# Retiming of planned stages around the end of the V phase: score evacuation, attention reduction and the first low-half split of gathered rows

A Trainium2 kernel in raw Bass, reviewed for correctness before it was run.

## The reference

~~~python
import numpy as np
import jax
import jax.numpy as jnp
def _softmax(x, axis=-1):
    return jax.nn.softmax(x, axis=axis)
def _gelu(x):
    return jax.nn.gelu(x, approximate=True)
def _silu(x):
    return jax.nn.silu(x)
def _sigmoid(x):
    return jax.nn.sigmoid(x)
def _layernorm(x, axis=-1, eps=1e-05):
    m = jnp.mean(x, axis=axis, keepdims=True)
    v = jnp.var(x, axis=axis, keepdims=True)
    return (x - m) / jnp.sqrt(v + eps)
def _scatter_add(tgt, idx, src, axis=0):
    return tgt.at[idx].add(src)
def _segment_sum(src, seg, n):
    return jax.ops.segment_sum(src, seg, n)
kernel_name = 'mk_xattn_ffn_d1_seqx_r2_4e2d91'
def setup_inputs(seed: int=0):
    np.random.seed(seed)
    _w = jnp.asarray
    def _rec_inputs():
        import jax
        import jax.numpy as jnp
        _rk = jax.random.key(seed)
        x = -0.000125 + 0.9999 * jax.random.normal(jax.random.fold_in(_rk, 1), (8, 512, 2048), jnp.float32)
        _lenS = 512 - jax.random.randint(jax.random.fold_in(_rk, 7), (8,), 0, max(1, 512 // 4) + 1, jnp.int32)
        _lenS2 = 512 - jax.random.randint(jax.random.fold_in(_rk, 8), (8,), 0, max(1, 512 // 4) + 1, jnp.int32)
        _ctx_4096P = jax.random.normal(jax.random.fold_in(_rk, 11), (8, 16, 2048), jnp.float32)
        _ctx_4096c = jax.random.dirichlet(jax.random.fold_in(_rk, 511), 0.3 * jnp.ones((16,), jnp.float32), (8, 512))
        _ctx_4096t = jnp.einsum('bsk,bkd->bsd', _ctx_4096c, _ctx_4096P)
        _ctx_4096t = _ctx_4096t * jax.lax.rsqrt(jnp.mean(jnp.square(_ctx_4096t)) + 1e-12) * 0.953939
        ctx_4096 = -1.52775e-05 + 0.999936 * (_ctx_4096t + 0.3 * jax.random.normal(jax.random.fold_in(_rk, 611), (8, 512, 2048), jnp.float32))
        return (x, ctx_4096)
    x, ctx_4096 = _rec_inputs()
    def _L0_xattn_setup():
        import jax, jax.numpy as jnp
        import numpy as np
        B, C, D = (8, 512, 2048)
        GROUPS = 8
        ATTN_SCALE = 1.0
        RESID = 1.0
        EPS = 1e-05
        key = jax.random.key(seed)
        ks = jax.random.split(key, 9)
        s = 1.0 / np.sqrt(C)
        return {'inp_q': jax.random.normal(ks[0], (B, C, D), jnp.float32), 'inp_k': jax.random.normal(ks[1], (B, C, D), jnp.float32), 'inp_v': jax.random.normal(ks[2], (B, C, D), jnp.float32), 'Wt': jax.random.normal(ks[3], (C, C), jnp.float32) * s, 'Wp': jax.random.normal(ks[4], (C, C), jnp.float32) * s, 'Wg': jax.random.normal(ks[5], (C, C), jnp.float32) * s, 'Wz': jax.random.normal(ks[6], (C, C // GROUPS), jnp.float32) * s, 'gn_w': jax.random.normal(ks[7], (C,), jnp.float32), 'gn_b': jax.random.normal(ks[8], (C,), jnp.float32)}
    _L0_xattn_all = _L0_xattn_setup()
    _L0_xattn_in = {k: v for k, v in _L0_xattn_all.items() if k in ('Wt', 'Wp', 'Wg', 'Wz', 'gn_w', 'gn_b')}
    del _L0_xattn_all
    def _L0_ffn_setup():
        import jax, jax.numpy as jnp
        import numpy as np
        B, L, H, Dh, M = (4, 1024, 16, 128, 512)
        D = H * Dh
        key = jax.random.key(seed)
        kx, ku, kd, kp = jax.random.split(key, 4)
        x = jax.random.normal(kx, (B, L, D), dtype=jnp.float32)
        up = jax.random.normal(ku, (H, Dh, M), dtype=jnp.float32)
        down = jax.random.normal(kd, (H, M, Dh), dtype=jnp.float32)
        perm = jax.random.permutation(kp, D)
        return {'x': x, 'up': up, 'down': down, 'perm': perm}
    _L0_ffn_all = _L0_ffn_setup()
    _L0_ffn_in = {k: v for k, v in _L0_ffn_all.items() if k in ('up', 'down', 'perm')}
    del _L0_ffn_all
    return {'x': x, 'ctx_4096': ctx_4096, 'L0_xattn_Wt': _L0_xattn_in['Wt'], 'L0_xattn_Wp': _L0_xattn_in['Wp'], 'L0_xattn_Wg': _L0_xattn_in['Wg'], 'L0_xattn_Wz': _L0_xattn_in['Wz'], 'L0_xattn_gn_w': _L0_xattn_in['gn_w'], 'L0_xattn_gn_b': _L0_xattn_in['gn_b'], 'L0_ffn_up': _L0_ffn_in['up'], 'L0_ffn_down': _L0_ffn_in['down'], 'L0_ffn_perm': _L0_ffn_in['perm']}
def reference(x, ctx_4096, L0_xattn_Wt, L0_xattn_Wp, L0_xattn_Wg, L0_xattn_Wz, L0_xattn_gn_w, L0_xattn_gn_b, L0_ffn_up, L0_ffn_down, L0_ffn_perm):
    import jax
    import jax.numpy as jnp
    def _L0_xattn_ref(inp_q, inp_k, inp_v, Wt, Wp, Wg, Wz, gn_w, gn_b):
        import jax, jax.numpy as jnp
        import numpy as np
        B, C, D = (8, 512, 2048)
        GROUPS = 8
        ATTN_SCALE = 1.0
        RESID = 1.0
        EPS = 1e-05
        residual = inp_v * RESID
        t = jnp.einsum('oc,bcd->bod', Wt, inp_v)
        p = jnp.einsum('oc,bcd->bod', Wp, inp_q)
        g = jnp.einsum('oc,bcd->bod', Wg, inp_k)
        b, c, d = t.shape
        cg = c // GROUPS
        tg = t.reshape(b, GROUPS, cg * d)
        pg = p.reshape(b, GROUPS, cg * d)
        gg = g.reshape(b, GROUPS, cg * d)
        att = jnp.sum(pg * gg, axis=-1, keepdims=True) * ATTN_SCALE
        x = (att * tg).reshape(b, c, d)
        xg = x.reshape(b, GROUPS, cg, d)
        Wzg = Wz.reshape(GROUPS, cg, cg)
        y = jnp.einsum('goi,bgid->bgod', Wzg, xg).reshape(b, c, d)
        yg = y.reshape(b, GROUPS, cg * d)
        mu = jnp.mean(yg, axis=-1, keepdims=True)
        var = jnp.var(yg, axis=-1, keepdims=True)
        yn = ((yg - mu) * jax.lax.rsqrt(var + EPS)).reshape(b, c, d)
        return yn * gn_w[None, :, None] + gn_b[None, :, None] + residual
    def _L0_ffn_ref(x, up, down, perm):
        import jax, jax.numpy as jnp
        import numpy as np
        B, L, H, Dh, M = (4, 1024, 16, 128, 512)
        D = H * Dh
        b, l, Dm = x.shape
        h, d = (up.shape[0], up.shape[1])
        unperm = jnp.argsort(perm)
        t = x.reshape(b * l, Dm)
        t = t[:, perm]
        t = t.reshape(b * l, h, d)
        t = jnp.einsum('bhd,hdm->bhm', t, up)
        t = jax.nn.gelu(t, approximate=False)
        t = jnp.einsum('bhm,hmd->bhd', t, down)
        t = t.reshape(b * l, h * d)
        t = t[:, unperm]
        out = t.reshape(b, l, Dm)
        return out
    x = x + _L0_xattn_ref(_layernorm(x, axis=-1), ctx_4096, ctx_4096, L0_xattn_Wt, L0_xattn_Wp, L0_xattn_Wg, L0_xattn_Wz, L0_xattn_gn_w, L0_xattn_gn_b)
    x = x + _L0_ffn_ref(_layernorm(x, axis=-1), L0_ffn_up, L0_ffn_down, L0_ffn_perm)
    return x
_drawn_inputs = setup_inputs
def setup_inputs(seed=0):
    import zlib
    import numpy as np
    out = dict(_drawn_inputs(seed))
    spreads = {}
    factors = {'L0_xattn_gn_b': 8.0}
    for name, (base, spread) in spreads.items():
        noise = np.random.default_rng([zlib.crc32(name.encode()), seed]).standard_normal(out[name].shape)
        drawn = base * np.exp(spread * noise) if base else spread * noise
        out[name] = jnp.asarray(drawn.astype(out[name].dtype))
    for name, factor in factors.items():
        out[name] = (out[name] * factor).astype(out[name].dtype)
    return out
~~~

## The kernel before

This version passed the check below.

Parts that the change does not touch are left out, as marked.

~~~python
from collections import Counter, defaultdict
from contextlib import ExitStack
import concourse.bass as bass
from concourse import mybir
F32 = mybir.dt.float32
F32R = mybir.dt.float32r
I32 = mybir.dt.int32
U32 = mybir.dt.uint32
ALU = mybir.AluOpType
ACT = mybir.ActivationFunctionType
AXIS = mybir.AxisListType
B = 8
C = 512
D = 2048
P = 128
NT = C // P
W = 512
NQ = D // W
ND = D // P
NM = 4
EPS = 1e-5
NRAW = 3
NFB = 6
TURN = [(15.9, 19.0, 22.3, 25.5)] + [(13.5, 17.7, 22.8, 30.65)] + [(13.5, 17.7, 22.2, 27.8)] + [(13.5, 18.8, 22.6, 27.8)] * 4
SBT = 5
CJ = 4
UPS = (0, 2, 3)
LOCAL = 3
STAGE = {(0, 0): (0, 1), (0, 1): (2, 3), (1, 0): (4, 5), (1, 1): (0, 1)}
S_EARLY = ([(-1 + 0.2 * dt, 0.5 + 0.2 * dt) for dt in range(4)],
           [(2.0, 2.5), (2.25, 2.75), (3.0, 3.25), (3.5, 3.75)])
S_LOAD = (-13, -10, -7, -2.8, -1, 3.2, 4.8, 6.8)
YHEADS = {1: (8, 9), 2: (4, 5, 6, 7)}
S_FIRST = ((-5.9, -4.9, -3.9, -2.9), (-9.9, -7.9, -5.9, -3.9))
S_LATE = {4: 2.55, 5: 2.8, 6: 3.3, 7: 4.4}
# ... lines 36 to 64 left out
def plan():
# ... lines 66 to 170 left out
    def s_fix(i, c1):
# ... lines 172 to 174 left out
        order.append(("s_fix", i, c1))
    def s_evh(i, c1):
        if c1 == 0:
            free["sev", i] = take(("R", 0, 0), ("R", 0, 1))
        t = n.up("sevh", i, c1)
        give(t, ("PP", c1 // 2, c1 % 2))
        order.append(("s_evh", i, c1))
    def s_evl(i, c1):
        t = n.up("sevl", i, c1)
        give(t, ("PP", c1 // 2, c1 % 2))
        if c1 == NT - 1:
            give(t, ("rs1",))
        order.append(("s_evl", i, c1))
    def y_mm(i, q, ot):
        free["y", i, q, ot] = take(("PP", 2 + ot // 2, ot % 2))
# ... lines 190 to 227 left out
    def v_mm(i, ot):
# ... lines 229 to 234 left out
        order.append(("v_mm", i, ot))
    def v_att(i, ot):
        if ot == 0:
            free["att", i] = take(("att",))
        t = n.up("att", i, ot)
        give(t, ("PP", ot // 2, ot % 2))
        if ot == blocks(i) - 1:
            give(t, *([("HX",)] if i > LOCAL else [("raw", slot["wg", i])] if i else [("SM", 0), ("SM", 1)]))
        order.append(("v_att", i, ot))
    def load_ab(r):
        free["ab", r] = take(*[("FB", k) for k in range(2, 6)])
# ... lines 246 to 376 left out
            if i < B - 1:
                fb, sm = [("FB", k) for k in range(4)], [("SM", k) for k in range(2)]
                slot["tb", i, q] = sm if i == 0 and q % 2 else fb
            else:
                slot["tb", i, q] = [("raw", ring("raw", NRAW))]
            free["tb", i, q] = take(*slot["tb", i, q])
        t = n.up("tr", i, q, ct)
        give(t, ("Z", q, ct))
        order.append(("turn", i, q, ct))
    def store_x(i, q):
        give(n.dma("xg", i, q, sem=f"xg{q}", count=4), *slot["tb", i, q])
        order.append(("store_x", i, q))
    def raw_w(h):
        for i in YHEADS:
            if h in YHEADS[i]:
                return [("raw", slot["c", i, 1 + YHEADS[i].index(h) // 2])]
        k = 2 * (h % 2)
        return [("FB", k), ("FB", k + 1)]
    def load_raw(h):
        sem = f"rh{h}" if h in YHEADS[1] + YHEADS[2] else f"rw{h % 2}"
        free["rw", h] = take(*raw_w(h))
        n.dma("rw", h, sem=sem, count=2)
        slot["rw", h] = raw_w(h)[0], sem
        order.append(("load_raw", h))
    def w_hi(h):
        k = h % 2
        free["wsp", h] = take(("WW", k, 0), ("WW", k, 1))
        give(n.up("whi", h), *raw_w(h))
        order.append(("w_hi", h))
    def w_lo(h):
        give(n.up("wlo", h), *raw_w(h))
        order.append(("w_lo", h))
    def keep_w(h):
        give(n.dma("wk", h, sem=f"wk{h % 2}"), ("WW", h % 2, 0), ("WW", h % 2, 1))
        order.append(("keep_w", h))
    def weights(w, j):
        return ("R", parts(1)[1], w - 2) if w in (2, 3) else ("WW", w % 2, j)
    def load_w(w, h, j):
        free["w", w, j] = free["w", w, 0] if w in (2, 3) and j else take(weights(w, j))
        n.dma("w", w, j, sem=f"w{w if w in (2, 3) else w % 2}{j}")
        order.append(("load_w", w, h, j))
    def gather(f, b, h, k):
        slot["fb", f] = k
        free["g", f] = take(("FB", k))
        n.dma("g", f, sem=f"fb{k}")
        order.append(("gather", f, b, h))
    def g_hi(f, b):
        free["ghi", f] = take(("G", f % 2))
        n.up("ghi", f)
        order.append(("g_hi", f, b))
    def g_lo(f, b):
        n.up("glo", f)
        order.append(("g_lo", f, b))
    def resid(f, b):
        n.up("rmul", f)
        give(n.up("radd", f), ("SM", b % 2))
        order.append(("resid", f, b))
    def up_mm(f, p, k, w):
        slot["up", f, p] = k
        free["up", f, p] = take(*banks(k))
        t = n.up("up", f, p)
        give(t, weights(w, 0))
        if p:
            give(t, ("G", f % 2))
        order.append(("up_mm", f, p, w))
    def gelu(f, p, kk, i):
        s = kk % 3
        buf = ("HX",) if s == 2 else ("R", parts(i)[0], s)
        slot["h", f, p] = buf
        free["h", f, p] = take(buf)
        n.up("hhi", f, p)
        n.up("gelu", f, p)
        order.append(("gelu", f, p))
    def h_lo(f, p):
        give(n.up("hlo", f, p), *banks(slot["up", f, p]))
        order.append(("h_lo", f, p))
    def dn_mm(f, p, w):
        if p == 0:
            free["dn", f] = take(("PP", 1, f % 2))
        t = n.up("dn", f, p)
        give(t, slot["h", f, p], weights(w, 1))
        order.append(("dn_mm", f, p, w))
    def add_r(f):
        give(n.up("rr", f), ("PP", 1, f % 2))
        order.append(("add_r", f))
    def scatter(f, b, h):
        k = slot["fb", f]
        give(n.dma("sc", f, sem=f"sc{k}"), ("FB", k))
        order.append(("scatter", f, b, h))
    def constants():
        n.up("half", 0)
        n.up("half", 1)
        for k in range(4):
            n.up("avg", k)
        n.up("zero", 0)
        n.up("zero", 1)
        n.up("bd0")
        order.append(("constants",))
    def load_setup():
        n.dma("wt")
        for g in range(2 * NT):
            n.dma("wz", g)
        for what in ("perm", "gw", "gb"):
            n.dma(what)
        order.append(("load_setup",))
    def load_wp():
        k = slot["wp"] = ring("raw", NRAW)
        free["wp"] = take(("raw", k))
        n.dma("wp", sem=f"raw{k}")
        order.append(("load_wp",))
    def wp_hi():
        give(n.up("wph"), ("raw", slot["wp"]))
        order.append(("wp_hi",))
    def wp_lo():
        give(n.up("wpl"), ("raw", slot["wp"]))
        order.append(("wp_lo",))
    def keep_wp():
        give(n.dma("wpk", count=2), ("HX",), ("G", 0), ("G", 1))
        order.append(("keep_wp",))
    def fold_mm():
        for pr in range(2):
            t = n.up("wc", pr)
        for q in range(NQ):
            for ct in range(NT):
                give(t, ("Z", q, ct))
        order.append(("fold_mm",))
    def fold_hi(pr):
        n.up("wch", pr)
        order.append(("fold_hi", pr))
    def fold_lo(pr):
        give(n.up("wcl", pr), *banks(2 + pr))
        order.append(("fold_lo", pr))
    put(-20, constants)
    put(3.2, load_setup)
    put(5.3, load_wp)
    put(8.0, wp_hi)
    put(8.1, wp_lo)
    put(21.5, keep_wp)
    put(9.5, fold_mm)
    for pr in range(2):
        put(10.5 + 0.1 * pr, fold_hi, pr)
        put(10.7 + 0.1 * pr, fold_lo, pr)
    for k, h in enumerate((10, 11, 12, 13, 14, 15, 0, 1, 2, 3)):
        t = 17 + 1.8 * k
        put(t, load_raw, h)
        put(t + 3.3, w_hi, h)
        put(t + 3.4, w_lo, h)
        put(t + 3.5, keep_w, h)
    base = [0, 36, 88, 156] + [223 + 66 * k for k in range(B - 4)]
    f = 0
    w = 0
    w_used = {}
    kept = []
    for i in range(B):
        s0 = base[i]
        nb = blocks(i)
        local = i >= LOCAL
        y0, v0, f0 = s0 + 16, s0 + 32, s0 + 32 + nb
        first = i == 0
        late = 1.0 if i == 1 else 0
        for k, h in enumerate(YHEADS.get(i, ())):
            put(y0 + (3.6, 5.6)[k // 2] + late, load_raw, h)
            put(y0 + 8.0 + 1.8 * k + late, w_hi, h)
            put(y0 + 8.1 + 1.8 * k + late, w_lo, h)
            put(y0 + 8.2 + 1.8 * k + late if k < len(YHEADS[i]) - 2 else f0 - 2.5, keep_w, h)
        for j in range(8):
            put(s0 + (-9 if (i, j) == (2, 2) else S_LOAD[j] if i > 1 else (-14, -10, -8)[j] if i and j < 3 else 2 * j - (5 if i or j else 10)), load_s, i, j)
        for dt in range(ND):
            t = s0 + (dt - 2.6 if i < 2 else S_FIRST[i > 2][dt] if dt < 4 else S_LATE.get(dt, dt - 2.6))
            put(t, s_hi, i, dt)
            put(t + 0.2, s_lo, i, dt)
            for c1 in range(NT):
                whole = i < 2 or dt > 3
                put(s0 + (dt + 0.08 * c1 if whole else S_EARLY[c1 // 2][dt][c1 % 2]), s_hh, i, dt, c1)
                put(s0 + (dt + 0.34 + 0.16 * c1 if whole else S_EARLY[c1 // 2][dt][c1 % 2]), s_mm, i, dt, c1)
        for q in range(NQ):
            for ct in range(NT):
                t = s0 + 6 + 2.1 * ct + 0.4 * q + (1.9 if ct == 3 else 0)
                t = 10.4 + 1.4 * ct + 0.22 * q if first else s0 + 11 + 2.1 * ct + 0.5 * q if i == 1 else t
                put(t, bn_x, i, ct, q)
        if first:
            for ct in range(NT):
                put(5.4 + 1.7 * ct, load_x, i, ct)
        put(y0 + 2.2 + late, aggr_x, i)
        put(y0 + (2.3 + late if i else 8), root_x, i)
        for q, t in enumerate((s0 + 9, s0 + 11, s0 + 13, y0 + 1.5 + late)):
            put(t, load_c, i, q)
        put(s0 + 12.6 if i > LOCAL else y0 + (12.4 if 0 < i < 3 else 4.2), load_wg, i)
        for q, t in enumerate((y0 - 3, y0 + 0.4, y0 + 4.3, y0 + 8.3)):
            put(t, y_hi, i, q)
            put(y0 + 9.15 if i > LOCAL and q == 3 else t + 0.2, y_lo, i, q)
        for q, t in enumerate((y0 - 1, y0 + 1.2, y0 + 2.6, y0 + 4.6)):
            for ct in range(NT):
                put(t + 0.25 * ct + late, row_c, i, q, ct)
                put(y0 - 1.5 + 2.4 * q + 0.5 * ct + 2 * late, add_c, i, q, ct)
        put(y0 + 5.8 + late, sum_c, i)
        put(y0 + 5.9 + late, store_sum, i)
        put(y0 + (7.1 if local else 7.6 + late), spread_sum, i)
        for c1 in range(NT):
            put(y0 + 10.0 + 0.55 * c1 if local else y0 + 11.3 + (0.6 if i < 2 else 0) + 0.6 * c1, s_fix, i, c1)
            put(y0 + 10.25 + 0.55 * c1 if local else y0 + 11.5 + (0.6 if i < 2 else 0) + 0.6 * c1, s_evh, i, c1)
            put(y0 + 10.9 + 0.55 * c1 if local else y0 + 12.2 + (0.6 if i < 2 else 0) + 0.6 * c1, s_evl, i, c1)
            for g in sums(i) if local else ():
                put(y0 + ((13.0, 14.2, 15.3, 16.6) if i == LOCAL else (12.7, 14.2, 15.7, 17.15))[c1] + 0.1 * g, s_dot, i, c1, g)
        if local:
            put(y0 + (17.2 if i == LOCAL else 17.7), dot_sum, i)
            for j, t in enumerate((6.2, 9.0) if i == LOCAL else (4.4, 6.2, 9.3, 13.2)):
                put(y0 + t, load_m, i, j)
        if i == LOCAL:
            put(f0 + 4, keep_wg)
        if i in (LOCAL, LOCAL + 1):
            r = i - LOCAL
            put(s0 + 1.2, load_ab, r)
            put(s0 + 4.0, ab_hi, r)
            put(s0 + 4.3, ab_lo, r)
            for e in range(2):
                put(s0 + 8.85 + 1.2 * e, m_mm, r, e)
                for pr in range(2):
                    t = s0 + 9.25 + 1.2 * (e + pr * e) + 0.05 * pr
                    put(t, m_ev, r, e, pr)
                    put(t + 0.4, store_m, r, e, pr)
        for q in range(NQ):
            for ot in range(NT):
                put(y0 + 4 * q + ot, y_mm, i, q, ot)
            for pr in range(2):
                t = y0 + 4 * q + 2 * pr + (3 if (i, q, pr) == (2, 3, 0) else 2)
                put(t, y_ev, i, q, pr)
                for e in range(2):
                    put(t + 0.6 + 0.5 * e, bn_y, i, q, 2 * pr + e)
        if i:
            put(s0 + 12.5 if i > LOCAL else y0 + 1, load_wph, i)
            put(y0 + 12.1, load_wpl, i)
        for ot in range(nb):
            put(v0 + ot + (0.5 if i and ot == nb - 1 else 0), v_mm, i, ot)
            put(v0 + ot + ((1.4 if i else 0.5) if ot == nb - 1 else 0.95), v_att, i, ot)
        put(v0 + nb - 0.6, aggr_y, i)
        later = 0 < i < B - 1
        gs0 = f0 + (3.9 if later else 0)
        put(gs0 + 1.2, g_mean_mm, i)
        put(gs0 + 1.25, g_mean, i)
        put(gs0 + (2.5 if later else 2.3), g_var_mm, i)
        put(gs0 + (2.55 if later else 2.35), g_var_a, i)
        put(gs0 + (2.6 if later else 2.4), g_root, i)
        put(gs0 + (3.9 if first or later else 5.25), g_var_b, i)
        last = i == B - 1
        for k in range(8):
            ct, hf = k // 2, k % 2
            t = f0 + 5 + 0.8 * k if first else f0 + 3.25 + 2 * (k + 2) if last else base[i + 1] - 0.3 + 0.95 * k
            put(t, x1_piece, i, ct, hf)
            put(t + (1.2 if last else 0.9), square_x1, i, ct, hf)
            if hf and not last:
                put(t + 0.1, load_x, i + 1, ct)
        put(gs0 + (4.1 if first or later else 5.26), mean_x1, i)
        e = f0 + 12 if first else f0 + 22.8 if last else base[i + 1] + 8.6
        put(e, sum_sq, i)
        put(e + 0.1, root_x1, i)
        put(e + 0.9, shift_x1, i)
        put(e + 1.8, turn_sd, i)
        put(e + 1.9, store_sd, i)
        put(f0 + 43 if last else f0 + 29.5 if i == 0 else e + 5, spread_sd, i)
        for ct in range(NT):
            for half in range(2 if last else 0):
                put(e + 1.1 + 1.5 * (4 * half + ct), xln2, i, ct, half)
            if not last:
                put(e + 1.1 + (0.6 if first else 0.9) * ct, xln2, i, ct)
        for q in range(NQ):
            t = base[i + 1] + TURN[i][q] if not last else e + (6.2, 8.9, 12.1, 14.7)[q]
            for ct in range(NT):
                put(t + (0.6 if last else 0.08 if (i, q) == (1, 3) else 0.25) * ct, turn, i, q, ct)
            put(t + 3 if last else base[i + 1] + (32 if i == 1 else 28.8 if i >= LOCAL - 1 else 28.3) if q == NQ - 1 else t + 1.3, store_x, i, q)
        ws = units(i)
        gs = [(b, h, x) for x, (h, bs) in enumerate(ws) for b in bs]
        if 1 < i < B - 1:
            gs[1], gs[2] = gs[2], gs[1]
        end = len(gs)
        for g, (b, h, x) in enumerate(gs):
            lead = f0 + 2 * g
            tg = max(lead - 6.5, v0 - 1)
            if i == 1 and g < 3:
                tg = v0 - 3.6 + 0.1 * g
            elif g == 0:
                tg = y0 + 7.9 if i == 2 else v0 - 3
            elif 1 < i < B - 1 and g == 1:
                tg = y0 + 13.3 if i == 2 else v0 - 2.2
            put(tg, gather, f, b, h, (g + (4 if i > 1 else 0)) % NFB)
            put(lead - (2.45 if g else 3.9 if i == 2 else 3.0), g_hi, f, b)
            put(lead - (2.1 if g else 3.7 if i == 2 else 1.7 if i > LOCAL else 2.8), g_lo, f, b)
            put(lead - 2.05, resid, f, b)
            for p in range(2):
                kk = 2 * g + p
                left = 2 * end - kk
                tu = f0 + (kk - 1 if kk else -1)
                td = f0 + kk + 1.5
                if left < 3:
                    td = f0 + 2 * end + (-0.5 * left if last else (1.5, 0)[left - 1])
                put(tu, up_mm, f, p, UPS[(kk - 2 * end) % 3], w + x)
                put(tu + 0.6, gelu, f, p, kk, i)
                put(tu + 1.2, h_lo, f, p)
                put(td, dn_mm, f, p, w + x)
                w_used[w + x] = (tu + 0.55, td + 0.55)
            put(td + 0.45, add_r, f)
            put(td + 0.6, scatter, f, b, h)
            f += 1
        for x, (h, bs) in enumerate(ws):
            for j in range(2):
                if x < 2 and i < 3:
                    kept.append((w + x, j, h))
                    continue
                if w + x in (2, 3):
                    t = f0 + 0.1 + 0.02 * (2 * x + j)
                else:
                    t = w_used[{4: 0, 5: 1, 6: 4, 7: 5}.get(w + x, w + x - 2)][j]
                t = max(t, (s0 + 2 if i > LOCAL else y0 + 7) + 2 * x) if x < 2 else t
                put(t, load_w, w + x, h, j)
        w += len(ws)
    for t, _, stage, a in sorted(tasks, key=lambda t: t[:2]):
        stage(*a)
    for x, j, h in kept:
        at["w", x, j] = at["wlo", h]
    return order, at, free, slot, n.n
class Passed:
    def __init__(self, engine, sems):
        self.engine, self.sems, self.seen = engine, sems, {}
    def wait_ge(self, sem, value):
        if self.seen.get(sem, 0) < value:
            self.seen[sem] = value
            self.engine.wait_ge(self.sems[sem], value)
def build(nc, *args):
    with ExitStack() as ctx:
        build_in(nc, ctx, *args)
def build_in(nc, ctx, x, cx, xT, cT, Wt, WpT, Wg, WpS, WgS, WzT, gnw, gnb, up, down, perm, outs):
    def sb(name, shape, dt=F32):
        return ctx.enter_context(nc.sbuf_tensor(name, shape, dt))
    def f32(ap):
        return ap.bitcast(F32)
    order, at, free, slot, total = plan()
    S = {name: ctx.enter_context(nc.semaphore("s_" + name)) for name in total}
    PP = [ctx.enter_context(nc.psum_tensor(f"PP{k}", [P, 2, 512], F32)) for k in range(4)]
    X = sb("X", [P, NT, D])
    Z = sb("Z", [P, NT, D])
    R = [sb(f"R{k}", [P, 8, 512], F32R) for k in range(3)]
    HX = sb("HX", [P, 4, 512], F32R)
    RAW = [sb(f"RAW{k}", [P, 4, 512]) for k in range(NRAW)]
    WC = sb("WC", [P, 2, NT, C], F32R)
    WW = [sb(f"WW{k}", [P, 4, 512], F32R) for k in range(2)]
    GG = sb("GG", [P, 4, 512], F32R)
    G = [GG[:, 2 * k:2 * k + 2, :] for k in range(2)]
    FB = sb("FB", [P, NFB, 512])
    SMM = sb("SMM", [P, 4, 512])
    SM = [SMM[:, 2 * k:2 * k + 2, :].rearrange("p a n -> p (a n)").rearrange("p (r k c) -> p k r c", r=4, k=2)
          for k in range(2)]
    avg = sb("avg", [P, P])
    every = sb("every", [P, P])
    dot = sb("dot", [P, 4, NT])
    dotj = sb("dotj", [P, 4, NT])
    ag = sb("ag", [P, 4])
    perm_sb = sb("perm_sb", [P, ND], I32)
    gw = sb("gw", [P, NT])
    gb = sb("gb", [P, NT])
    half = sb("half", [P, 2, NT])
    bn1 = sb("bn1", [P, NT, NQ * 6])
    bny = sb("bny", [P, NT, NQ * 6])
    mv1 = sb("mv1", [P, NT, 2])
    mvy = sb("mvy", [P, NT, 2])
    sq = sb("sq", [P, NT, 2])
    vr = sb("vr", [P, NT])
    nm1 = sb("nm1", [P, 2, NT])
    ve = sb("ve", [P, 3, NT])
    rs = sb("rs", [P, 3, NT])
    nmu = sb("nmu", [P, NT])
    nm2 = sb("nm2", [P, NT])
    sxc = sb("sxc", [P, NT, NQ])
    scol = sb("scol", [P, NT])
    colc = sb("colc", [P, 32])
    rowc = sb("rowc", [P, 32])
    cold = sb("cold", [P, 32])
    rowd = sb("rowd", [P, 32])
    sd = cold[:, 0:2 * NT].rearrange("p (k t) -> p k t", k=2)
    am = sb("am", [P, 2, NT])
    gm = sb("gm", [P, 2, NT])
    sm = sb("sm", [P, 6, NT])
    bc = sb("bc", [P, NT])
    xg_d = [nc.dram_tensor(f"xg_scratch{b}", [D, C], F32, kind="Internal") for b in range(B)]
    w_d = nc.dram_tensor("w_scratch", [ND, P, 4, 512], F32, kind="Internal")
    m_d = nc.dram_tensor("m_scratch", [NT, P, 4, C], F32, kind="Internal")
    wg_d = nc.dram_tensor("wg_scratch", [P, 4, 256], F32, kind="Internal")
    wp_d = nc.dram_tensor("wp_scratch", [P, 8, 512], F32, kind="Internal")
    vs_d = nc.dram_tensor("vs_scratch", [B, C], F32, kind="Internal")
    vq_d = nc.dram_tensor("vq_scratch", [B, 4, 2, P], F32, kind="Internal")
    def cols(k):
        return slice(k * W, (k + 1) * W)
    def part(k):
        return slice(k * P, (k + 1) * P)
    def raw_tile(h):
        name, k = slot["rw", h][0]
        return FB[:, k:k + 2, :] if name == "FB" else RAW[k][:, 2 * (h % 2):2 * (h % 2) + 2, :]
    def s_bank(c1):
        return PP[c1 // 2][:, c1 % 2, :]
    def s_tile(i, dt, lo):
        u, h = slot["half", i, dt]
        return R[u][:, 4 * h + 2 * lo:4 * h + 2 * lo + 2, :]
    def s_raw(i, dt):
        return RAW[slot["s", i, dt // 2]][:].rearrange("p (w t) c -> p w t c", w=2)[:, :, dt % 2, :]
    def h_tile(f, p, lo):
        name, *k = slot["h", f, p]
        if name == "HX":
            return HX[:, 2 * lo:2 * lo + 2, :]
        return R[k[0]][:, 4 * k[1] + 2 * lo:4 * k[1] + 2 * lo + 2, :]
    def rows_of(f):
        return FB[:, slot["fb", f], :]
    def w_tile(w):
        return R[2][:, 4 * (w - 2):4 * (w - 2) + 4, :] if w in (2, 3) else WW[w % 2]
    def wpl_unit(i):
        return R[2 if i % 2 else 1] if i else GG
    def wg_tile(i, ot):
        if i > LOCAL:
            return f32(HX[:, 2 * ot:2 * ot + 2, 256:512])
        return (RAW[slot["wg", i]] if i else SMM)[:, ot, :].rearrange("p (s o) -> p s o", s=2)
    def m_part(i, c1, g):
        if i == LOCAL:
            return RAW[slot["m", i, c1 // 2]][:, 2 * (c1 % 2) + g - 2, :]
        return RAW[slot["m", i, c1]][:, g, :]
    def g_bank(i):
        return PP[3][:, 1, :] if i == 0 else PP[1][:, 1, :]
    def tb_tile(i, q):
        name, k = slot["tb", i, q][0]
        t = FB[:, 0:4, :] if name == "FB" else SMM[:] if name == "SM" else RAW[k][:]
        return t.rearrange("p a n -> p (a n)").rearrange("p (b c r) -> p b c r", b=16, c=4)
    def tb_part(i, q, r):
        return tb_tile(i, q)[32 * r:32 * r + 32].rearrange("j b c r -> j b (c r)")
    def xg_rows(i, q, r):
        return xg_d[i][cols(q), part(r)].rearrange("(b j) c -> j b c", j=32)
    def perm_of(h):
        return bass.IndirectOffsetOnAxis(ap=perm_sb[:, h:h + 1].bitcast(U32), axis=0)
    def tensor(eng):
        pe = Passed(eng, S)
        for stage, *a in order:
            if stage == "fold_mm":
                pe.wait_ge(*at["wt",])
                pe.wait_ge(*at["wz", 7])
                for ct in range(NT):
                    for ot in range(NT):
                        t = eng.matmul(PP[2 + ct // 2][:, ct % 2, part(ot)], Z[:, ot, part(ct)],
                                       Z[:, 0, 1024 + ot * P:1024 + (ot + 1) * P], start=True, stop=True)
                    if ct % 2:
                        t.then_inc(S["wc"], 1)
            elif stage == "s_hh":
                i, dt, c1 = a
                pe.wait_ge(*at["shi", i, dt])
                if dt == 0:
                    for t in free["sb", i, c1]:
                        pe.wait_ge(*t)
                hi = s_tile(i, dt, 0)
                eng.matmul(s_bank(c1), hi[:, 0, part(c1)], hi[:, 1, :], start=(dt == 0), stop=False)
            elif stage == "s_mm":
                i, dt, c1 = a
                pe.wait_ge(*at["slo", i, dt])
                hi, lo = s_tile(i, dt, 0), s_tile(i, dt, 1)
                eng.matmul(s_bank(c1), lo[:, 0, part(c1)], hi[:, 1, :], start=False, stop=False)
                eng.matmul(s_bank(c1), hi[:, 0, part(c1)], lo[:, 1, :], start=False,
                           stop=(dt == ND - 1)).then_inc(S["smm"], 1)
            elif stage == "y_mm":
                i, q, ot = a
                for t in free["y", i, q, ot]:
                    pe.wait_ge(*t)
                pe.wait_ge(*at["wch", 1])
                pe.wait_ge(*at["wcl", 1])
                pe.wait_ge(*at["yhi", i, q])
                u = R[slot["y", i, q]]
                for l in range(2):
                    for ct in range(NT):
                        eng.matmul(PP[2 + ot // 2][:, ot % 2, :], WC[:, l, ct, part(ot)], u[:, ct, :],
                                   start=(l == 0 and ct == 0), stop=False)
                pe.wait_ge(*at["ylo", i, q])
                for ct in range(NT):
                    t = eng.matmul(PP[2 + ot // 2][:, ot % 2, :], WC[:, 0, ct, part(ot)], u[:, 4 + ct, :],
                                   start=False, stop=(ct == NT - 1))
                t.then_inc(S["ymm"], 1)
            elif stage == "v_mm":
                i, ot = a
                for t in free["v", i, ot]:
                    pe.wait_ge(*t)
                pe.wait_ge(*(at["wphl", i] if i else at["wph",]))
                pe.wait_ge(*at["sevh", i, NT - 1])
                for j, l in enumerate((HX, wpl_unit(i))):
                    if j:
                        pe.wait_ge(*(at["wpll", i] if i else at["wpl",]))
# ... lines 864 to 930 left out
    def scalar(eng):
        act = Passed(eng, S)
        for stage, *a in order:
# ... lines 934 to 975 left out
            elif stage == "y_ev":
# ... lines 977 to 980 left out
                eng.copy(Z[:, 2 * pr:2 * pr + 2, cols(q)], PP[2 + pr][:]).then_inc(S["yev"], 1)
            elif stage == "s_evh":
                i, c1 = a
                act.wait_ge(*at["sfix", i, c1])
# ... lines 985 to 1029 left out
    def vector(eng):
        dve = Passed(eng, S)
        for stage, *a in order:
# ... lines 1033 to 1124 left out
            elif stage == "s_fix":
# ... lines 1126 to 1130 left out
                eng.scalar_tensor_tensor(out=bank, in0=FB[:, SBT, :],
                                         scalar=nmu[:, c1:c1 + 1], in1=bank, op0=ALU.mult,
                                         op1=ALU.add).then_inc(S["sfix"], 1)
            elif stage == "s_evl":
                i, c1 = a
                dve.wait_ge(*at["sevh", i, c1])
# ... lines 1137 to 1143 left out
            elif stage == "aggr_y":
# ... lines 1145 to 1153 left out
                eng.tensor_copy(am[:, 1, :], mvy[:, :, 0]).then_inc(S["mvy"], 1)
            elif stage == "v_att":
                i, ot = a
                dve.wait_ge(*at["vmm", i, ot])
# ... lines 1158 to 1250 left out
            elif stage == "turn":
# ... lines 1252 to 1256 left out
                eng.transpose(tb_tile(i, q)[:, :, ct, :],
                              Z[:, ct, cols(q)].rearrange("p (b j) -> p b j", j=32)).then_inc(S["tr"], 1)
            elif stage == "g_lo":
                f, b = a
                dve.wait_ge(*at["ghi", f])
# ... lines 1262 to 1364 left out
    def sync(eng):
        sp = Passed(eng, S)
        for stage, *a in order:
# ... lines 1368 to 1419 left out
            elif stage == "load_wg":
# ... lines 1421 to 1430 left out
                for t in free["wg", a[0]]:
                    sp.wait_ge(*t)
                nb = blocks(a[0])
                eng.dma_start(RAW[k][:, 0:nb, :], Wg[0:nb * P, :].rearrange("(t p) o -> p t o", p=P)).then_inc(
                    S[f"raw{k}"], 16)
            elif stage == "keep_wg":
# ... lines 1437 to 1519 left out
def kernel(x, ctx_4096, L0_xattn_Wt, L0_xattn_Wp, L0_xattn_Wg, L0_xattn_Wz, L0_xattn_gn_w, L0_xattn_gn_b,
# ... lines 1521 to 1537 left out
    for name, a in ins.items():
        a = np.ascontiguousarray(a)
        arrays["in_" + name] = a
        args.append(nc.dram_tensor("in_" + name, a.shape, mybir.dt.from_np(a.dtype), kind="ExternalInput").ap())
    args.append([nc.dram_tensor(f"out_{b}", (2048, 512), F32, kind="ExternalOutput").ap() for b in range(8)])
# ... lines 1543 to 1548 left out
~~~

## The change

The kernel orders every engine's work by planned times, and the plan derives its semaphore waits from the same order. This change moves the last score-bank evacuation of batch `LOCAL` slightly later. For the batches after it, the last `v_att` now sits just ahead of `aggr_y`, and the first `g_lo` moves earlier. The aim is to have the attention factor ready sooner and to remove bubbles on the vector engine at the hand-over to the FFN phase.

~~~diff
--- before.py
+++ after.py
@@ -573,10 +573,10 @@
         put(y0 + 5.9 + late, store_sum, i)
         put(y0 + (7.1 if local else 7.6 + late), spread_sum, i)
         for c1 in range(NT):
             put(y0 + 10.0 + 0.55 * c1 if local else y0 + 11.3 + (0.6 if i < 2 else 0) + 0.6 * c1, s_fix, i, c1)
-            put(y0 + 10.25 + 0.55 * c1 if local else y0 + 11.5 + (0.6 if i < 2 else 0) + 0.6 * c1, s_evh, i, c1)
-            put(y0 + 10.9 + 0.55 * c1 if local else y0 + 12.2 + (0.6 if i < 2 else 0) + 0.6 * c1, s_evl, i, c1)
+            put(y0 + 10.25 + 0.55 * c1 + (0.2 if (i, c1) == (LOCAL, 3) else 0) if local else y0 + 11.5 + (0.6 if i < 2 else 0) + 0.6 * c1, s_evh, i, c1)
+            put(y0 + 10.9 + 0.55 * c1 + (0.2 if (i, c1) == (LOCAL, 3) else 0) if local else y0 + 12.2 + (0.6 if i < 2 else 0) + 0.6 * c1, s_evl, i, c1)
             for g in sums(i) if local else ():
                 put(y0 + ((13.0, 14.2, 15.3, 16.6) if i == LOCAL else (12.7, 14.2, 15.7, 17.15))[c1] + 0.1 * g, s_dot, i, c1, g)
         if local:
             put(y0 + (17.2 if i == LOCAL else 17.7), dot_sum, i)
@@ -607,9 +607,9 @@
             put(s0 + 12.5 if i > LOCAL else y0 + 1, load_wph, i)
             put(y0 + 12.1, load_wpl, i)
         for ot in range(nb):
             put(v0 + ot + (0.5 if i and ot == nb - 1 else 0), v_mm, i, ot)
-            put(v0 + ot + ((1.4 if i else 0.5) if ot == nb - 1 else 0.95), v_att, i, ot)
+            put(v0 + ot + ((0.38 if i > LOCAL else 1.4 if i else 0.5) if ot == nb - 1 else 0.95), v_att, i, ot)
         put(v0 + nb - 0.6, aggr_y, i)
         later = 0 < i < B - 1
         gs0 = f0 + (3.9 if later else 0)
         put(gs0 + 1.2, g_mean_mm, i)
@@ -659,9 +659,9 @@
             elif 1 < i < B - 1 and g == 1:
                 tg = y0 + 13.3 if i == 2 else v0 - 2.2
             put(tg, gather, f, b, h, (g + (4 if i > 1 else 0)) % NFB)
             put(lead - (2.45 if g else 3.9 if i == 2 else 3.0), g_hi, f, b)
-            put(lead - (2.1 if g else 3.7 if i == 2 else 1.7 if i > LOCAL else 2.8), g_lo, f, b)
+            put(lead - (2.1 if g else 3.7 if i == 2 else 2.15 if i > LOCAL else 2.8), g_lo, f, b)
             put(lead - 2.05, resid, f, b)
             for p in range(2):
                 kk = 2 * g + p
                 left = 2 * end - kk
~~~

## The check

The check is the build for the chip, then a run in the instruction-level simulator with its race detector on. The run must end, and the outputs must be finite and agree with the reference within bounds. The ways it can end:

A. it passes
B. a data race: two accesses to the same memory (SBUF, PSUM or DRAM) that nothing orders, a PSUM bank conflict among them
C. a semaphore race: a wait that different increments can meet, or an increment or clear that is not ordered with a wait and can change what the wait sees
D. deadlock or hang: instructions wait on each other for ever, whether the build finds the cycle, the simulator stops, or the run times out
E. NaN or inf turns up in an output or on the way
F. wrong values: finite, but they differ from the reference by more than the check allows
G. a read of memory that was never written or still holds another tile's data, or an access out of bounds
H. the build refuses the kernel: no space, an operand or instruction that the hardware rules do not allow, or a check of the builder such as low-precision accumulation
I. the chip stops the program with an error

## The review, before the run

The times are more than hints. `for t, _, stage, a in sorted(tasks, key=lambda t: t[:2])` runs the stages in time order. Each `take` then picks up the release ticks that earlier `give` calls left. Moving a stage past another on the same engine changes program order. Moving it past another that shares a buffer changes which waits are emitted.

**`v_att` against `v_mm`, i > LOCAL (least trusted).** The sizes suggest `blocks(i)` is 2 for i = 4..7. `wg_tile` takes two rows of the four-row `HX` per `ot`, and `wg_scratch` is [P, 4, 256]. The argument needs only nb ≥ 1.
- The unchanged `put(v0 + ot + (0.5 if i and ot == nb - 1 else 0), v_mm, i, ot)` puts the last `v_mm` at v0 + 1.5.
- The last `v_att` moves from v0 + 2.4 to v0 + 1.38. That is just before `aggr_y` at v0 + 1.4, but also 0.12 before the matmul it consumes.
- For i = 4, v0 = 255, so `v_att(4, 1)` is planned at 256.38 and `v_mm(4, 1)` at 256.5.

In the plan, `v_att` executes `give(t, ("PP", ot // 2, ot % 2))`, which releases bank ("PP", 0, 1) with its own `att` tick. `v_mm(4, 1)` is processed after it. Its body is left out, but the tensor engine runs `for t in free["v", i, ot]: pe.wait_ge(*t)`. That list must be the take of the bank it writes, the same ("PP", 0, 1). The list now holds the tick of `att(4, 1)`.

The vector engine's `v_att` begins with `dve.wait_ge(*at["vmm", i, ot])`. So PE waits for `att(4, 1)` before it writes the bank, and DVE waits for `vmm(4, 1)` before it produces that tick.

With one increment per stage and block counts 4, 4, 4, 3, 2, `att(4, 1)` is the 17th in its series and so is `vmm(4, 1)`. Both counters stop at 16. `Passed` does not drop the PE wait, because no earlier wait can have seen 17. Both queues are in order, so nothing later rescues them.

There is a secondary effect. The next user of that bank, an `up_mm` with slot 0, would no longer find the `att` release, because `v_mm` consumed it if `take` clears the list. That wait would already stand at `v_mm` on the same engine, so none would be missing, and execution never gets there.

**Other batches.** For i = 1..3 the last `v_att` stays at +1.4 against `v_mm` at +0.5. For i = 0 it is +0.5 against 0. Both are in the right order. The non-last `ot` uses 0.95 against 0.

**`HX` release.** `v_att` gives `("HX",)` earlier in the plan, but the tick still follows `vmm` at run time. Its next planned user is a later `gelu`. Safe on its own.

**`g_lo`, g = 0, i > LOCAL.** It moves from v0 + 0.3 to v0 − 0.15. `g_hi` stays at v0 − 1.0 and `up_mm` at v0 + 1. `g_lo` gives nothing and waits on `at["ghi", f]`. Safe.

**`s_evh`/`s_evl` for (LOCAL, 3).** They move to y0 + 12.1 and y0 + 12.75. `s_fix` is at y0 + 11.65, the first `s_dot` at y0 + 13.2 and the first `v_mm` at y0 + 16. Producer and consumer order is kept. `y_ev` at y0 + 12.0 now precedes this `s_evh` on the scalar engine. It needs the y matmuls and the parts of `Z` that earlier `turn` stages free, both planned before it, so no cycle arises.

**Values, shapes, dtypes.** No operand, address or arithmetic changes. Numerics, bounds and hardware operand rules are those of the version that passed.

The only way out is an omitted `v_mm` body that takes its bank earlier than its own place in the order. The per-`ot` key `free["v", i, ot]` argues against that.

A 5%, B 3%, C 1%, D 87%, E 0.5%, F 1%, G 0.5%, H 1.5%, I 0.5%

Forecast: D.

## The result

The version deadlocked.

~~~text
DeadlockException: Deadlock detected!
simulate(): machine quiescent with 54 timeline(s) still parked — deadlock:
  core 0 I-11164: parked on SemWait { wait: SyncWait { sync_type: semaphore, id: 184, ant_name: Some("s_up"), wait_mode: sem_ge_imm, wait_value: Some(82), wait_reg: None }, receive_overhead_ns: 8 }
  core 0 I-11165: parked on DeviceAcquire { device: Engine { engine: Activation, component: WAIT_STAGE }, role: OTHER, parts: DeviceParts { mask: 65535, mode: 0 } }
  core 0 I-11167: parked on DeviceAcquire { device: Engine { engine: Activation, component: WAIT_STAGE }, role: OTHER, parts: DeviceParts { mask: 65535, mode: 0 } }
  core 0 I-11170: parked on DeviceAcquire { device: Engine { engine: Activation, component: WAIT_STAGE }, role: OTHER, parts: DeviceParts { mask: 65535, mode: 0 } }
  core 0 I-13927: parked on SemWait { wait: SyncWait { sync_type: semaphore, id: 151, ant_name: Some("s_vmm"), wait_mode: sem_ge_imm, wait_value: Some(17), wait_reg: None }, receive_overhead_ns: 7 }
  core 0 I-13929: parked on DeviceAcquire { device: Engine { engine: DVE, component: WAIT_STAGE }, role: OTHER, parts: DeviceParts { mask: 65535, mode: 0 } }
  core 0 I-13930: parked on DeviceAcquire { device: Engine { engine: DVE, component: WAIT_STAGE }, role: OTHER, parts: DeviceParts { mask: 65535, mode: 0 } }
  core 0 I-13931: parked on DeviceAcquire { device: Engine { engine: DVE, component: WAIT_STAGE }, role: OTHER, parts: DeviceParts { mask: 65535, mode: 0 } }
  core 0 I-13932: parked on DeviceAcquire { device: Engine { engine: DVE, component: WAIT_STAGE }, role: OTHER, parts: DeviceParts { mask: 65535, mode: 0 } }
  core 0 I-13934: parked on DeviceAcquire { device: Engine { engine: DVE, component: WAIT_STAGE }, role: OTHER, parts: DeviceParts { mask: 65535, mode: 0 } }
  core 0 I-13935: parked on DeviceAcquire { device: Engine { engine: DVE, component: WAIT_STAGE }, role: OTHER, parts: DeviceParts { mask: 65535, mode: 0 } }
  core 0 I-13937: parked on DeviceAcquire { device: Engine { engine: DVE, component: WAIT_STAGE }, role: OTHER, parts: DeviceParts { mask: 65535, mode: 0 } }
  core 0 I-16439: parked on SemWait { wait: SyncWait { sync_type: semaphore, id: 181, ant_name: Some("s_glo"), wait_mode: sem_ge_imm, wait_value: Some(42), wait_reg: None }, receive_overhead_ns: 35 }
  core 0 I-16441: parked on DeviceAcquire { device: Engine { engine: Pool, component: WAIT_STAGE }, role: OTHER, parts: DeviceParts { mask: 65535, mode: 0 } }
[cut]
~~~

## The repair

A later version passed the same check. Against the failing version:

~~~diff
--- before.py
+++ after.py
@@ -571,19 +571,19 @@
                 put(y0 - 1.5 + 2.4 * q + 0.5 * ct + 2 * late, add_c, i, q, ct)
         put(y0 + 5.8 + late, sum_c, i)
         put(y0 + 5.9 + late, store_sum, i)
         put(y0 + (7.1 if local else 7.6 + late), spread_sum, i)
         for c1 in range(NT):
             put(y0 + 10.0 + 0.55 * c1 if local else y0 + 11.3 + (0.6 if i < 2 else 0) + 0.6 * c1, s_fix, i, c1)
             put(y0 + 10.25 + 0.55 * c1 + (0.2 if (i, c1) == (LOCAL, 3) else 0) if local else y0 + 11.5 + (0.6 if i < 2 else 0) + 0.6 * c1, s_evh, i, c1)
             put(y0 + 10.9 + 0.55 * c1 + (0.2 if (i, c1) == (LOCAL, 3) else 0) if local else y0 + 12.2 + (0.6 if i < 2 else 0) + 0.6 * c1, s_evl, i, c1)
             for g in sums(i) if local else ():
-                put(y0 + ((13.0, 14.2, 15.3, 16.6) if i == LOCAL else (12.7, 14.2, 15.7, 17.15))[c1] + 0.1 * g, s_dot, i, c1, g)
+                put(y0 + ((13.0, 14.2, 15.3, 16.6) if i == LOCAL else (12.7, 14.2, 15.7, 17.25))[c1] + 0.1 * g, s_dot, i, c1, g)
         if local:
             put(y0 + (17.2 if i == LOCAL else 17.7), dot_sum, i)
             for j, t in enumerate((6.2, 9.0) if i == LOCAL else (4.4, 6.2, 9.3, 13.2)):
                 put(y0 + t, load_m, i, j)
         if i == LOCAL:
             put(f0 + 4, keep_wg)
         if i in (LOCAL, LOCAL + 1):
             r = i - LOCAL
             put(s0 + 1.2, load_ab, r)
@@ -602,20 +602,20 @@
                 t = y0 + 4 * q + 2 * pr + (3 if (i, q, pr) == (2, 3, 0) else 2)
                 put(t, y_ev, i, q, pr)
                 for e in range(2):
                     put(t + 0.6 + 0.5 * e, bn_y, i, q, 2 * pr + e)
         if i:
             put(s0 + 12.5 if i > LOCAL else y0 + 1, load_wph, i)
             put(y0 + 12.1, load_wpl, i)
         for ot in range(nb):
             put(v0 + ot + (0.5 if i and ot == nb - 1 else 0), v_mm, i, ot)
-            put(v0 + ot + ((0.38 if i > LOCAL else 1.4 if i else 0.5) if ot == nb - 1 else 0.95), v_att, i, ot)
-        put(v0 + nb - 0.6, aggr_y, i)
+            put(v0 + ot + ((0.52 if i > LOCAL else 1.4 if i else 0.5) if ot == nb - 1 else 0.95), v_att, i, ot)
+        put(v0 + nb - (0.4 if i > LOCAL else 0.6), aggr_y, i)
         later = 0 < i < B - 1
         gs0 = f0 + (3.9 if later else 0)
         put(gs0 + 1.2, g_mean_mm, i)
         put(gs0 + 1.25, g_mean, i)
         put(gs0 + (2.5 if later else 2.3), g_var_mm, i)
         put(gs0 + (2.55 if later else 2.35), g_var_a, i)
         put(gs0 + (2.6 if later else 2.4), g_root, i)
         put(gs0 + (3.9 if first or later else 5.25), g_var_b, i)
         last = i == B - 1
~~~

## Which parts matter

Each of these was run through the same check:

- only the part of the repair at lines 580 to 580 (from `put(y0 + ((13.0, 14.2, 15.3, 16.6) if i == LOCAL else (12.7, 14.2, 15.`) of the failing version: deadlocked, as before
- only the part of the repair at lines 611 to 612 (from `put(v0 + ot + ((0.38 if i > LOCAL else 1.4 if i else 0.5) if ot == nb `) of the failing version: passed the check

## Why

**The fault.** It lies in one branch of `put(v0 + ot + ((0.38 if i > LOCAL else 1.4 if i else 0.5) if ot == nb - 1 else 0.95), v_att, i, ot)`. For i > LOCAL, the last `v_att` is planned at v0 + nb − 1 + 0.38. The unchanged line above it plans the matmul that `v_att` consumes at v0 + nb − 1 + 0.5.

For i = 4, s0 = 223 and v0 = 255. `blocks` is left out, but the spacing of `base` fits nb = 2: f0 = 257, and the next base is 289, which leaves room for 16 units of length 2. The same reckoning gives 0, 8, 16 and 16 units for batches 0 to 3, so batch 4 starts at f = 40. The stages that matter here, in planned order, are:

- DVE: `g_lo` of f = 40 at 254.85, `v_att(4,0)` at 255.95, `v_att(4,1)` at 256.38, `aggr_y` at 256.4, `g_lo` of f = 41 at 256.9.
- PE: `v_mm(4,0)` at 255, `up_mm(40,0)` at 256, `v_mm(4,1)` at 256.5, `up_mm(40,1)` at 257.

So `v_att(4,1)` comes before `v_mm(4,1)` in the plan. When the plan processes it, `give(t, ("PP", ot // 2, ot % 2))` releases bank ("PP", 0, 1) with the tick of `att(4,1)`. `v_mm(4,1)` is processed after it, and its take of that bank picks up this tick.

At run time PE reaches `v_mm(4,1)` and executes `for t in free["v", i, ot]:`, waiting for the `att` tick. DVE reaches `v_att(4,1)` and executes `dve.wait_ge(*at["vmm", i, ot])`. Each waits for the other. The build does not object, because `at` is complete before any engine's stream is written.

**The message.** With blocks 4, 4, 4, 3, 2 and one tick per stage, `v_mm(4,1)` is the 17th, and DVE is parked on `s_vmm` at 17. With two up ticks per unit, `up_mm(40,0)` is tick 81 and `up_mm(40,1)` is tick 82. An Activation instruction waits for `s_up` at 82, so PE stopped between the two, and `v_mm(4,1)` is planned there. Pool waits for `s_glo` at 42, the `g_lo` of f = 41, which is queued on DVE behind the blocked `v_att`. The last two waiters are victims.

**The repair.** The runs of parts decide.

- Lines 611 to 612 alone pass. The offset 0.52 puts `v_att(4,1)` at 256.52, after `v_mm(4,1)` at 256.5. The bank's release by `att(4,1)` then falls to a later taker, such as `up_mm(41,0)`, which has slot 0. This cures the fault: the circular wait is no longer generated. The gap of 0.02 only fixes the sort order, and the semaphores do the ordering.
- `aggr_y` moves to 256.6 in the same part, which keeps it behind `v_att`. In the version before the change it stood at 256.4, ahead of `v_mm(4,1)`, and that version passed. Its early place was therefore not the fault. Moving `v_att` without it was not run.
- Line 580, the last `s_dot`, has nothing to do with it: alone it still deadlocks, and without it the check passes.
- The new times of `s_evh`, `s_evl` and `g_lo` remain in the passing version, so they are not the cause.

**Not settled.** PE's own parked entry is in the part of the message that is cut, and the body of `v_mm` in the plan is left out. The exact wait PE sat on, and its value, are inferred.

## On a chip

Most likely it would hang on a chip as well, because the two waits are in the emitted engine streams and are not an objection of the checker. The Trainium skill's "Debugging Trainium Hangs" names an unsatisfiable set of semaphore waits as a cause of hangs, and its PSUM page calls the VectorE queue strict FIFO, so nothing behind the blocked `v_att` could free it. No chip run is shown.

## The review in hindsight

The review was right in the letter and, as far as the message shows, in the mechanism. The deciding step was to put numbers on the two planned times, "`v_att(4, 1)` is planned at 256.38 and `v_mm(4, 1)` at 256.5". It then followed the bank's tick through `give` and the PE loop over `free["v", i, ot]`, instead of treating the times as hints.

Its count of 17 for `s_vmm` is the value the tool printed. It treated the left-out `v_mm` body as the one open point, and rightly let the key per `ot` argue for an ordinary take at that place. The same arithmetic on `up_mm` would also have foretold that the streams stop between the up ticks 81 and 82.

## What to carry to other kernels

Where a planner derives waits from the order in which stages are processed, a retimed consumer that also releases the buffer its own producer takes must still come after that producer, even on another engine. Otherwise the producer takes the buffer with the consumer's release as its wait, and the two wait for each other. For each moved stage, work out the planned time with every offset for the special trips (here the +0.5 on the last `v_mm`), and compare it with the stages whose ticks it waits on and with the takers of what it gives. Check each branch of the condition, since here only the batches after `LOCAL` were inverted.
